# A change to a kernel

A Trainium2 kernel in raw Bass. Each change is traced through the code before it is run; then its result is given, and at the end why.

## The inputs

From the reference program:

~~~python
kernel_name = 'mk_hybrid_d1_jaxref_r8_2a3c00'
~~~

The reference program's inputs, by name, type and shape:

~~~text
L0_attn_a_x: float32 [8, 512, 128]
L0_attn_a_w_qkv: float32 [384, 128]
L0_attn_a_w_proj: float32 [128, 128]
L0_attn_a_b_proj: float32 [128]
L0_attn_b_W_in: float32 [772, 128]
L0_attn_b_conv_w: float32 [512, 4]
L0_attn_b_conv_b: float32 [512]
L0_attn_b_dt_bias: float32 [4]
L0_attn_b_A_log: float32 [4]
L0_attn_b_D: float32 [4]
L0_attn_b_norm_w: float32 [256]
L0_attn_b_W_out: float32 [128, 256]
L0_ffn_scale: float32 [128]
L0_ffn_gate_w: float32 [16, 128]
L0_ffn_gate_b: float32 [16]
L0_ffn_mlp1_w: float32 [16, 256, 128]
L0_ffn_mlp1_b: float32 [16, 256]
L0_ffn_mlp2_w: float32 [16, 128, 128]
L0_ffn_mlp2_b: float32 [16, 128]
~~~

## The kernel

This version passes the check below. Parts that the changes do not touch are left out, as marked.

~~~python
from contextlib import ExitStack
import numpy as np
import concourse.bass as bass
from concourse import mybir
F32 = mybir.dt.float32
F32R = mybir.dt.float32r
BF16 = mybir.dt.bfloat16
ALU = mybir.AluOpType
ACT = mybir.ActivationFunctionType
AX = mybir.AxisListType
P = 128
NB = 8
SEQ = 512
NT = SEQ // P
D = 128
NE = 16
TOPK = 4
I = 128
HEAD = 8
LN_EPS = 1e-5
ALPHA = 1.702
LIMIT = 7.0
CONV_W = 4
NH = 4
HD = 64
DI = NH * HD
NJ = 4
PARTS = 3
PSTEP = 32
LOWEST = -3.0e38
PE_TILES = (0, 1)
DVE_TILES = (2, 3)
def build(nc, x, w_qkv, w_proj, b_proj, W_in, conv_w, conv_b, dt_bias, A_log, Dskip, norm_w, W_out,
          ffn_scale, gate_w, gate_b, mlp1_w, mlp1_b, mlp2_w, mlp2_b, out):
    with ExitStack() as ctx:
        def sb(name, shape, dt=F32):
            return ctx.enter_context(nc.sbuf_tensor(name, shape, dt))
        def sem(name):
            return ctx.enter_context(nc.semaphore(name))
        X = sb("X", [P, NB, NT, D])
        ffn_hi = sb("ffn_hi", [P, NB, SEQ], F32R)
        ffn_lo = sb("ffn_lo", [P, NB, SEQ], F32R)
        route = sb("route", [PARTS * PSTEP, NB, SEQ], BF16)
        ident = sb("ident", [P, P])
# ... lines 45 to 47 left out
        after = sb("after", [P, P])
# ... lines 49 to 54 left out
        vec_row = sb("vec_row", [1, 160])
        scale_col = sb("scale_col", [P, 1])
        w1_rows = sb("w1_rows", [P, NE, D])
        w2_rows = sb("w2_rows", [P, NE, I])
        b1_rows = sb("b1_rows", [NE, 2 * I])
        b2_rows = sb("b2_rows", [PARTS * PSTEP, D])
        a_qk = sb("a_qk", [P, D])
        vpg = sb("vpg", [P, 2 * D + NE])
        wvT, wpT, gateT = vpg[:, 0:D], vpg[:, D:2 * D], vpg[:, 2 * D:]
        vecs = sb("vecs", [P, 160])
        w1_hi = sb("w1_hi", [P, NE, I], F32R)
        w1_lo = sb("w1_lo", [P, NE, I], F32R)
        w2_hi = sb("w2_hi", [P, NE, D], F32R)
        w2_lo = sb("w2_lo", [P, NE, D], F32R)
        b1T = sb("b1T", [P, NE])
        b2_parts = sb("b2_parts", [PARTS * PSTEP, PARTS, D], BF16)
        ln1_st = sb("ln1_st", [P, NT, 6])
        ln1_mv = sb("ln1_mv", [P, NT, 2])
# ... lines 73 to 79 stand in the diff
        t0 = sb("t0", [P, NT, D])
        tT = sb("tT", [P, SEQ])
# ... lines 82 to 87 left out
        in_rows = sb("in_rows", [P, 6, D])
        dt_rows = sb("dt_rows", [NH, D])
        out_rows = sb("out_rows", [P, DI])
        conv_taps = sb("conv_taps", [P, NJ, CONV_W])
        col_rows = sb("col_rows", [NJ + 2, P])
        cols = sb("cols", [P, NJ + 2])
        conv_bias, norm_col = cols[:, 0:NJ], cols[:, NJ:]
        tapT = sb("tapT", [P, len(PE_TILES), CONV_W, P])
        bcT = sb("bcT", [P, len(DVE_TILES), P])
        zT = sb("zT", [P, DI])
        dtT = sb("dtT", [P, NH])
        outT = sb("outT", [P, 2, D])
        skip_diag = sb("skip_diag", [P, 2, P])
        neg_A = sb("neg_A", [P, NH])
        with ExitStack() as stage:
            def own(name, shape, dt=F32):
# ... lines 104 to 111 stand in the diff
            neg_max = own("neg_max", [P, NT])
            row_sum = own("row_sum", [P, NT])
            row_rec = own("row_rec", [P, NT])
        with ExitStack() as stage:
            NR = 4
            act_ring = own("act_ring", [P, 2, SEQ])
            s_ring = own("s_ring", [P, 2, SEQ])
            s_hi = own("s_hi", [P, NR, SEQ], F32R)
            s_lo = own("s_lo", [P, NR, SEQ], F32R)
# ... lines 121 to 126 stand in the diff
            dt_tmp = own("dt_tmp", [P, 7, NT * NH])
# ... lines 128 to 131 left out
            tap_rows = segs
# ... lines 133 to 147 left out
            gT = own("gT", [P, 2, SEQ])
        ps = ctx.enter_context(nc.psum_tensor("ps", [P, 8, 512], F32))
        def bank(i):
            return ps[:, i, :]
# ... lines 152 to 157 stand in the diff
        prep_sb = sem("prep_sb")
        prep2_ps = sem("prep2_ps")
        prep2_sb = sem("prep2_sb")
        prep2_hi = sem("prep2_hi")
        b2_split = sem("b2_split")
        stored = sem("stored")
# ... lines 164 to 168 left out
        VB, VG, VDT, VA, VD = 0, D, D + NE, D + NE + NH, D + NE + 2 * NH
# ... lines 170 to 172 left out
        S1 = {n: sem("attn_" + n) for n in (
            "stats", "aggr", "rstd", "xn", "xnT_ps", "xnT", "q_ps", "q", "v_ps", "v", "scores", "max", "probs",
            "pT_ps", "pT", "o_ps", "rec", "o", "y_ps", "xb", "x1")}
# ... lines 176 to 179 left out
        R1 = router_sems("router1_")
# ... lines 181 to 185 left out
        M = {n: sem("ssm_" + n) for n in (
            "stats", "aggr", "rstd", "xn", "uT_ps", "uT", "cv_ps", "tap", "conv", "raw", "xs", "z_ps", "z_raw", "zs", "dt_ps", "dt_x",
            "dt_m", "dt_u", "log", "dt", "a", "dk_ps", "decay", "ramp", "cb_ps", "cb", "xb_ps", "xb", "seg_ps", "segs",
            "gram", "end", "xw", "st_ps", "state_d", "state", "y_ps", "y_off", "y", "g", "sq", "rms", "gn", "gT_ps",
            "gT", "o_ps", "x")}
        w_ssm = sem("w_ssm")
        taps_ready = sem("taps_ready")
        prep3_ps = sem("prep3_ps")
        prep3_sb = sem("prep3_sb")
        block = ctx.enter_context(nc.Block())
        PREP3 = 9
        PH = len(PE_TILES)
        def wait(eng, s, value):
# ... lines 199 to 219 stand in the diff
        @block.sync
        def _(eng):
            eng.dma_start(X[:, 0, :, :], x[0].rearrange("(p r) d -> p r d", r=NT)).then_inc(x_first, 16)
# ... lines 223 to 231 stand in the diff
            eng.dma_start(b1_rows[:, :], mlp1_b).then_inc(w_ffn, 16)
            eng.dma_start(in_rows[:, :, :], W_in[0:6 * P].rearrange("(m p) d -> p m d", p=P)).then_inc(w_ssm, 16)
            eng.dma_start(dt_rows[:, :], W_in[6 * P:]).then_inc(w_ssm, 16)
            eng.dma_start(out_rows[:, :], W_out).then_inc(w_ssm, 16)
            eng.dma_start(conv_taps[:, :, :], conv_w.rearrange("(j p) w -> p j w", p=P)).then_inc(w_ssm, 16)
            eng.dma_start(col_rows[0:NJ, :], conv_b.rearrange("(j p) -> j p", p=P)).then_inc(w_ssm, 16)
# ... lines 238 to 246 left out
        def _(eng):
# ... lines 248 to 295 left out
            def router_stash(R, b):
                eng.wait_ge(R["t"], b + 1).then_inc(gate_pool, 1)
                eng.wait_ge(R["t_hi"], b + 1).then_inc(gate_pool, 1)
                eng.tensor_tensor(ffn_lo[:, b, :], tT[:, :], ffn_hi[:, b, :].bitcast(F32),
                                  ALU.subtract).then_inc(R["stash"], 1)
            def ln1_chain(b):
                wait(eng, S1["aggr"], NT * b + NT)
                wait(eng, S1["xn"], NT * b)
                eng.tensor_tensor(ln1_ve[:, :], ln1_mv[:, :, 1], eps4[:, :], ALU.add).then_inc(S1["rstd"], 1)
                wait(eng, S1["rstd"], 2 * b + 1)
# ... lines 306 to 324 stand in the diff
                eng.tensor_tensor(ln1_ve[:, :], ln1_mv[:, :, 1], eps4[:, :], ALU.add).then_inc(M["rstd"], 1)
                wait(eng, M["rstd"], 2 * b + 1)
                eng.tensor_tensor(ln1_rs[:, :], ln1_ve[:, :], mhalf4[:, :], ALU.pow).then_inc(M["rstd"], 1)
            def ramps(b, par, c):
# ... lines 329 to 364 left out
            def step(i, odd, first, second, third, fourth):
# ... lines 366 to 385 left out
                if first:
                    ramps(i + 1, 1 - odd, 0)
                    ramps(i + 1, 1 - odd, 1)
                if second:
                    gate(i, odd, 3)
                    rms(i, 3)
# ... lines 392 to 427 stand in the diff
                wait(eng, R["stash"], b)
                eng.activation(tT[:, :], bank(at), ACT.Copy, scale=scale_col[:, 0:1]).then_inc(R["t"], 1)
                eng.wait_ge(R["t"], b + 1).then_inc(gate_act, 1)
                eng.activation(ffn_hi[:, b, :], tT[:, :], ACT.Copy).then_inc(R["t_hi"], 1)
            def router_exp(R, b):
                wait(eng, R["shift"], b + 1)
                wait(eng, R["em"], b)
                eng.activation(rt_tmp[:, 1, :, :], rt_tmp[:, 0, :, :], ACT.Exp).then_inc(R["exp"], 1)
            def router_out(R, b, rt_bank):
# ... lines 437 to 466 stand in the diff
            def split(F, b, e):
                wait(eng, F["s"], NE * b + e + 1)
                wait(eng, F["out"], NE * b + e + 1 - NR)
                wait(eng, F["lo"], NE * b + e + 1 - NR)
# ... lines 471 to 476 stand in the diff
                        eng.activation(act_ring[:, e % 2, :], bank(e % 4), ACT.Silu, bias=b1T[:, e:e + 1],
                                       scale=ALPHA).then_inc(F["act"], 1)
                        if e:
# ... lines 480 to 518 stand in the diff
                wait(eng, M["cv_ps"], NJ * b + k + 1)
                wait(eng, M["xs"], b)
                eng.activation(conv_acc[:, j, :], bank(6 + k), ACT.Identity, bias=conv_bias[:, j:j + 1],
                               scale=conv_taps[:, j, CONV_W - 1:CONV_W]).then_inc(M["tap"], 1)
# ... lines 523 to 638 left out
            with eng.Fori(2, NB) as b:
                ffn(F2, b, False)
            ffn(F2, NB, False, True)
# ... lines 642 to 647 stand in the diff
                for r in range(NT):
                    eng.bn_aggr(ln1_mv[:, r, :], ln1_st[:, r, :]).then_inc(S1["aggr"], 1)
            def xn_out(b):
                wait(eng, S1["rstd"], 2 * b + 2)
                wait(eng, S1["xnT_ps"], b)
# ... lines 653 to 662 stand in the diff
                    wait(eng, S1["probs"], NT * (b - 1) + r + 1)
# ... lines 664 to 676 stand in the diff
                eng.tensor_tensor(X[:, b, :, :], bank(5).rearrange("p (r d) -> p r d", r=NT), X[:, b, :, :],
                                  ALU.add).then_inc(S1["x1"], 1)
            def router_stats(R, b, before):
                eng.wait_ge(before, b + 1).then_inc(gate_dve, 1)
                for r in range(NT):
                    eng.bn_stats(rt_st[:, r, :], X[:, b, r, :]).then_inc(R["stats"], 1)
# ... lines 683 to 685 left out
            def router_norm(R, b):
                wait(eng, R["pool"], 9 * b + 9)
                wait(eng, R["t_ps"], b)
                for r in range(NT):
                    eng.tensor_scalar(t0[:, r, :], X[:, b, r, :], rt_mv[:, r, 0:1], rt_small[:, 6, r:r + 1],
                                      ALU.subtract, ALU.mult).then_inc(R["t0"], 1)
                eng.wait_ge(R["t0"], NT * b + NT).then_inc(gate_dve, 1)
                for r in range(NT):
# ... lines 694 to 699 stand in the diff
            def router_top(R, b):
                sh, ex, mk, em, rt, rest = (rt_tmp[:, k, :, :] for k in range(6))
                eng.wait_ge(R["lg"], b + 1).then_inc(gate_dve, 1)
                for r in range(NT):
                    eng.max(top8[:, r, :], logits[:, r, 0:NE]).then_inc(R["max"], 1)
                wait(eng, R["max"], NT * b + NT)
                eng.memset(top8[:, :, TOPK:], LOWEST).then_inc(R["cut"], 1)
                wait(eng, R["exp"], b)
                eng.tensor_tensor(sh, logits[:, :, 0:NE], top8[:, :, 0:1].to_broadcast([P, NT, NE]),
                                  ALU.subtract).then_inc(R["shift"], 1)
                eng.wait_ge(R["cut"], b + 1).then_inc(gate_dve, 1)
                for r in range(NT):
                    eng.match_replace(replaced[:, r, :], top8[:, r, :], logits[:, r, :], LOWEST).then_inc(R["rep"], 1)
                wait(eng, R["rep"], NT * b + NT)
                eng.tensor_tensor(mk, replaced[:, :, 0:NE], logits[:, :, 0:NE], ALU.not_equal).then_inc(R["mask"], 1)
            def router_weights(R, b):
# ... lines 716 to 727 left out
                link(eng.tensor_tensor(rt, em, rt_sum[:, 1, :].unsqueeze(2).to_broadcast([P, NT, NE]), ALU.mult))
# ... lines 729 to 731 left out
# ... lines 732 to 785 stand in the diff
                eng.tensor_tensor(s_lo[:, e % NR, :], s_ring[:, e % 2, :], s_hi[:, e % NR, :].bitcast(F32),
                                  ALU.subtract).then_inc(F["lo"], 1)
            def ffn(F, b, peeled, tail=False):
                for e in range(NE):
                    if e == 9 and (tail or not peeled):
                        wait(eng, F["back"], b)
# ... lines 792 to 804 left out
            eng.wait_ge(prep2_sb, 10)
            ffn(F1, 0, True)
            ffn(F1, 1, False)
# ... lines 808 to 823 stand in the diff
            def ssm_stats(b):
                for r in range(NT):
                    eng.bn_stats(ln1_st[:, r, :], X[:, b, r, :]).then_inc(M["stats"], 1)
# ... lines 827 to 976 left out
            with eng.Fori(2, NB) as b:
                ffn(F2, b, False)
            ffn(F2, NB, False, True)
# ... lines 980 to 1011 stand in the diff
                    wait(eng, S1["probs"], NT * b + r + 1)
# ... lines 1013 to 1032 stand in the diff
                bank_free()
                for r in range(NT):
                    mm = eng.transpose(bank(at)[:, r * P:(r + 1) * P], t0[:, r, :], ident[:, :])
                mm.then_inc(R["t_ps"], 1)
            def router_logits(R, b, lg_bank, bank_free):
                wait(eng, R["t"], b + 1)
                bank_free()
                for r in range(NT):
                    mm = eng.matmul(lg_bank[:, r * NE:(r + 1) * NE], tT[:, r * P:(r + 1) * P], gateT, start=True, stop=True)
                mm.then_inc(R["lg_ps"], 1)
            def router_parts(R, b, rt_bank, bank_free):
                wait(eng, R["lo"], b + 1)
                bank_free()
                for r in range(NT):
# ... lines 1047 to 1083 stand in the diff
                wait(eng, F["lo"], NE * b + e + 1)
                if e == 0:
                    wait(eng, F["acc_sb"], b)
# ... lines 1087 to 1113 left out
            eng.wait_ge(prep2_sb, 10)
            eng.wait_ge(b2_split, 4)
            eng.wait_ge(R1["stash"], NB)
            ffn(F1, 0, True)
            ffn(F1, 1, False)
# ... lines 1119 to 1141 stand in the diff
                wait(eng, M["z_raw"], 2 * b)
                for r in range(NT):
                    mm = eng.transpose(bank(7)[:, r * P:(r + 1) * P], xn[:, r, :], ident[:, :])
                mm.then_inc(M["uT_ps"], 1)
            def project_in(b, k):
# ... lines 1147 to 1169 stand in the diff
                wait(eng, M["a"], b + 1)
                wait(eng, M["state"], (NT - 1) * b)
                a_all = dt_a[:, par, 1, :, :].rearrange("p c h -> p (c h)")
# ... lines 1173 to 1175 left out
            def front(b, par, c):
                n = NT * b + c
                at = slice(c * P, (c + 1) * P)
# ... lines 1179 to 1306 left out
~~~

## The check

Each version is built for the chip and then run in the instruction-level simulator with its race detector on. The run must end, and the outputs must be finite and agree with the reference within bounds. A version can fail by a data race, a semaphore race, a deadlock, NaN or inf, wrong values, a read of memory that it has not written, or a refusal by the build. The simulator fills memory that was never written with NaN and refuses most reads of bytes that still belong to an earlier tile.

## Change 1, to the kernel above

~~~diff
--- before.py
+++ after.py
@@ -73,7 +73,6 @@
         ln1_ve = sb("ln1_ve", [P, NT])
         ln1_rs = sb("ln1_rs", [P, NT])
         xn = sb("xn", [P, NT, D])
-        xnT = sb("xnT", [P, SEQ])
         rt_st = sb("rt_st", [P, NT, 6])
         rt_mv = sb("rt_mv", [P, NT, 2])
         rt_small = sb("rt_small", [P, 9, NT])
@@ -104,8 +103,9 @@
                 return stage.enter_context(nc.sbuf_tensor(name, shape, dt))
             proj_rows = own("proj_rows", [P, D])
             qkv_rows = own("qkv_rows", [P, 3, D])
-            qT = own("qT", [P, SEQ])
-            v = own("v", [P, NT, D])
+            xnT = own("xnT", [P, 2, SEQ])
+            qT = own("qT", [P, 2, SEQ])
+            v = own("v", [P, 2, NT, D])
             probs = own("probs", [P, NT, SEQ])
             probsT = own("probsT", [P, NT, NT, P])
             attn = own("attn", [P, NT, D])
@@ -121,6 +121,7 @@
             acc_sb = own("acc_sb", [P, SEQ])
             b2_rest = own("b2_rest", [PARTS * PSTEP, 2, D])
         with ExitStack() as stage:
+            uT = own("uT", [P, SEQ])
             conv_acc = own("conv_acc", [P, NJ, SEQ])
             xs = own("xs", [P, 2, NJ, SEQ])
             zs = own("zs", [P, 2, NT, DI])
@@ -152,6 +153,7 @@
         x_first = sem("x_first")
         x_rest = sem("x_rest")
         w_attn = sem("w_attn")
+        w_vecs = sem("w_vecs")
         w_ffn = sem("w_ffn")
         consts = sem("consts")
         prep_ps = sem("prep_ps")
@@ -199,21 +201,15 @@
             if isinstance(value, int) and value <= 0:
                 return
             eng.wait_ge(s, value)
-        def skew(eng, step, count=NB):
-            step(-1, True, False, False)
-            step(0, True, True, False)
-            step(1, True, True, True)
-            with eng.Fori(2, count - 1) as i:
-                step(i, True, True, True)
-            step(count - 1, False, True, True)
-            step(count, False, False, True)
-        def skew_pairs(eng, step, count=NB):
+        def skew_pairs(eng, step, count=NB, tail=()):
             for i in range(-1, 3):
                 step(i, i % 2, True, i >= 0, i >= 1, i >= 2)
             with eng.Fori(3, count - 2, 2) as i:
                 step(i, 1, True, True, True, True)
                 step(i + 1, 0, True, True, True, True)
             for i in range(count - 1, count + 2):
+                if tail and i >= count:
+                    tail[i - count]()
                 step(i, i % 2, False, i < count, i <= count, True)
         def least(a, cap):
             return min(a, cap) if isinstance(a, int) else a
@@ -223,9 +219,6 @@
             eng.dma_start(qkv_rows[:, :, :], w_qkv.rearrange("(m p) d -> p m d", p=P)).then_inc(w_attn, 16)
             eng.dma_start(proj_rows[:, :], w_proj).then_inc(w_attn, 16)
             eng.dma_start(gate_rows[:, :], gate_w).then_inc(w_attn, 16)
-            for at, src in ((VB, b_proj), (VG, gate_b), (VDT, dt_bias), (VA, A_log), (VD, Dskip)):
-                eng.dma_start(vec_row[0:1, at:at + src.shape[0]], src.rearrange("(a n) -> a n", a=1)).then_inc(w_attn, 16)
-            eng.dma_start(scale_col[:, :], ffn_scale.rearrange("(p a) -> p a", a=1)).then_inc(w_attn, 16)
             eng.dma_start(X[:, 1:NB, :, :], x[1:NB].rearrange("b (p r) d -> p b r d", r=NT)).then_inc(x_rest, 16)
             eng.dma_start(w1_rows[:, :, :], mlp1_w.rearrange("e (i two) d -> i two e d", two=2)[:, 0]).then_inc(w_ffn, 16)
             eng.dma_start(w2_rows[:, :, :], mlp2_w.rearrange("e h i -> h e i")).then_inc(w_ffn, 16)
@@ -306,19 +299,21 @@
                 eng.tensor_tensor(ln1_rs[:, :], ln1_ve[:, :], mhalf4[:, :], ALU.pow).then_inc(S1["rstd"], 1)
             def add_bias(b):
                 eng.wait_ge(S1["xn"], NT * b + NT).then_inc(gate_pool, 1)
+                if isinstance(b, int) and b == 0:
+                    eng.wait_ge(prep_sb, 3)
                 eng.tensor_tensor(X[:, b, :, :], X[:, b, :, :],
                                   b_proj_all.unsqueeze(1).to_broadcast([P, NT, D]), ALU.add).then_inc(S1["xb"], 1)
             eng.wait_ge(consts, N_CONST)
-            eng.wait_ge(prep_sb, 3)
-            def step(i, first, second, third):
+            def step(i, odd, first, second, third, fourth):
+                if first:
+                    ln1_chain(i + 1)
+                if fourth:
+                    router_stash(R1, i - 2)
                 if third:
                     router_chain(R1, i - 1)
                 if first:
-                    ln1_chain(i + 1)
                     add_bias(i + 1)
-                if third:
-                    router_stash(R1, i - 1)
-            skew(eng, step)
+            skew_pairs(eng, step)
             def ssm_norm(b):
                 wait(eng, M["aggr"], NT * b + NT)
                 wait(eng, M["xn"], NT * b)
@@ -392,36 +387,50 @@
             skew_pairs(eng, step)
         @block.scalar
         def _(eng):
+            for at, src in ((VB, b_proj), (VG, gate_b), (VDT, dt_bias), (VA, A_log), (VD, Dskip)):
+                eng.dma_start(vec_row[0:1, at:at + src.shape[0]], src.rearrange("(a n) -> a n", a=1)).then_inc(w_vecs, 16)
+            eng.dma_start(scale_col[:, :], ffn_scale.rearrange("(p a) -> p a", a=1)).then_inc(w_vecs, 16)
             eng.wait_ge(prep_ps, 1)
             eng.activation(a_qk[:, :], bank(0)[:, 0:D], ACT.Copy, scale=float(HEAD) ** -0.5).then_inc(prep_sb, 1)
             eng.wait_ge(prep_ps, 2)
             eng.activation(vpg[:, :], bank(1)[:, 0:2 * D + NE], ACT.Copy).then_inc(prep_sb, 1)
             eng.wait_ge(prep_ps, 3)
             eng.activation(vecs[:, 0:VEND], bank(2)[:, 0:VEND], ACT.Copy).then_inc(prep_sb, 1)
-            def exps(b):
-                for r in range(NT):
+            def exps(b, rs):
+                for r in rs:
                     wait(eng, S1["max"], NT * b + r + 1)
                     if r == 0:
                         wait(eng, S1["rec"], b)
                     wait(eng, S1["pT_ps"], NT * (b - 1) + r + 1)
                     eng.activation(probs[:, r, :], bank(r), ACT.Exp, bias=neg_max[:, r:r + 1],
                                    accum_out=row_sum[:, r:r + 1]).then_inc(S1["probs"], 1)
-            def pT(b):
-                for r in range(NT):
+            def pT(b, rs):
+                for r in rs:
                     wait(eng, S1["pT_ps"], NT * b + r + 1)
                     wait(eng, S1["o_ps"], b)
                     eng.activation(probsT[:, r, :, :], bank(r).rearrange("k (t q) -> k t q", t=NT),
                                    ACT.Copy).then_inc(S1["pT"], 1)
-            def xnT_out(b):
+            def xnT_out(b, par):
                 wait(eng, S1["xnT_ps"], b + 1)
-                wait(eng, S1["v_ps"], b)
-                wait(eng, S1["scores"], NT * b)
-                eng.activation(xnT[:, :].rearrange("d (p r) -> d r p", r=NT),
+                wait(eng, S1["v_ps"], b - 1)
+                wait(eng, S1["scores"], NT * (b - 1))
+                eng.activation(xnT[:, par, :].rearrange("d (p r) -> d r p", r=NT),
                                bank(4).rearrange("d (r p) -> d r p", r=NT), ACT.Copy).then_inc(S1["xnT"], 1)
-            def v_out(b):
+            def q_out(b, par):
+                wait(eng, S1["q_ps"], b + 1)
+                wait(eng, S1["scores"], NT * (b - 1))
+                eng.activation(qT[:, par, :], bank(4), ACT.Copy).then_inc(S1["q"], 1)
+            def v_out(b, par):
                 wait(eng, S1["v_ps"], b + 1)
-                wait(eng, S1["o_ps"], b)
-                eng.activation(v[:, :, :], bank(6).rearrange("k (t h) -> k t h", t=NT), ACT.Copy).then_inc(S1["v"], 1)
+                wait(eng, S1["o_ps"], b - 1)
+                eng.activation(v[:, par, :, :], bank(6).rearrange("k (t h) -> k t h", t=NT), ACT.Copy).then_inc(S1["v"], 1)
+            def attn_out(b):
+                wait(eng, S1["rec"], b + 1)
+                wait(eng, S1["o_ps"], b + 1)
+                wait(eng, S1["y_ps"], b)
+                for r in range(NT):
+                    eng.activation(attn[:, r, :], bank(5)[:, r * D:(r + 1) * D], ACT.Copy,
+                                   scale=row_rec[:, r:r + 1]).then_inc(S1["o"], 1)
             def router_t(R, b, at):
                 wait(eng, R["t_ps"], b + 1)
                 wait(eng, R["lg_ps"], b)
@@ -437,30 +446,52 @@
                 eng.wait_ge(R["rt_ps"], b + 1).then_inc(gate_act, 1)
                 eng.activation(route[:, b, :], rt_bank.bitcast(BF16)[0:PARTS * PSTEP, 0:SEQ],
                                ACT.Copy).then_inc(R["route"], 1)
-            def step(i, first, second, third):
-                if second:
-                    exps(i)
-                if third:
-                    router_t(R1, i - 1, 6)
-                if second:
-                    pT(i)
-                if first:
-                    xnT_out(i + 1)
-                if third:
-                    router_exp(R1, i - 1)
-                if first:
-                    v_out(i + 1)
-                if third:
-                    router_out(R1, i - 1, bank(4))
-            skew(eng, step)
-            for quad in range(NE // 4):
-                eng.wait_ge(prep2_ps, quad + 1)
-                eng.activation(w1_hi[:, 4 * quad:4 * quad + 4, :], bank(quad).rearrange("d (e i) -> d e i", e=4),
-                               ACT.Copy).then_inc(prep2_hi, 1)
-            for quad in range(NE // 4):
-                eng.wait_ge(prep2_ps, 4 + quad + 1)
-                eng.activation(w2_hi[:, 4 * quad:4 * quad + 4, :], bank(quad).rearrange("i (e h) -> i e h", e=4),
-                               ACT.Copy, scale=(LIMIT + 1.0) / ALPHA).then_inc(prep2_hi, 1)
+            def step(i, odd, first, second, third, fourth):
+                if second:
+                    exps(i, (0, 1))
+                if fourth:
+                    router_t(R1, i - 2, 7)
+                if second:
+                    exps(i, (2, 3))
+                    pT(i, range(NT))
+                if first:
+                    xnT_out(i + 1, 1 - odd)
+                if fourth:
+                    router_exp(R1, i - 2)
+                if first:
+                    q_out(i + 1, 1 - odd)
+                    v_out(i + 1, 1 - odd)
+                if second:
+                    attn_out(i)
+                if fourth:
+                    router_out(R1, i - 2, bank(7))
+            def expert_weights_1():
+                for quad in range(NE // 4):
+                    eng.wait_ge(prep2_ps, quad + 1)
+                    eng.activation(w1_hi[:, 4 * quad:4 * quad + 4, :], bank(quad).rearrange("d (e i) -> d e i", e=4),
+                                   ACT.Copy).then_inc(prep2_hi, 1)
+            def expert_weights_2():
+                for quad in range(NE // 4):
+                    eng.wait_ge(prep2_ps, 4 + quad + 1)
+                    eng.activation(w2_hi[:, 4 * quad:4 * quad + 4, :], bank(quad).rearrange("i (e h) -> i e h", e=4),
+                                   ACT.Copy, scale=(LIMIT + 1.0) / ALPHA).then_inc(prep2_hi, 1)
+                for k in range(PH):
+                    eng.wait_ge(prep3_ps, k + 1)
+                    eng.activation(tapT[:, k, :, :], bank(k).rearrange("d (w c) -> d w c", w=CONV_W),
+                                   ACT.Copy).then_inc(prep3_sb, 1)
+                eng.wait_ge(prep3_ps, PH + 1)
+                eng.activation(bcT[:, :, :], bank(2)[:, 0:2 * P].rearrange("d (j c) -> d j c", j=2),
+                               ACT.Copy).then_inc(prep3_sb, 1)
+                eng.activation(zT[:, :], bank(2)[:, 2 * P:4 * P], ACT.Copy).then_inc(prep3_sb, 1)
+                eng.wait_ge(prep3_ps, PH + 2)
+                eng.activation(dtT[:, :], bank(3)[:, 0:NH], ACT.Copy).then_inc(prep3_sb, 1)
+                eng.activation(cols[:, :], bank(3)[:, NH:NH + NJ + 2], ACT.Copy).then_inc(prep3_sb, 1)
+                eng.wait_ge(prep3_sb, PH + 4)
+                for j in range(2):
+                    eng.activation(outT[:, j, :], bank(3)[:, P * (j + 1):P * (j + 2)], ACT.Copy,
+                                   scale=norm_col[:, j:j + 1]).then_inc(prep3_sb, 1)
+                eng.activation(neg_A[:, :], vecs[:, VA:VA + NH], ACT.Exp).then_inc(prep3_sb, 1)
+            skew_pairs(eng, step, tail=(expert_weights_1, expert_weights_2))
             eng.wait_ge(prep2_ps, 9)
             eng.activation(b1T[:, :], bank(4)[:, 0:NE], ACT.Copy, scale=ALPHA).then_inc(prep2_sb, 1)
             eng.activation(top_col[:, :], limit_col[:, :], ACT.Silu, scale=ALPHA).then_inc(prep2_sb, 1)
@@ -471,6 +502,10 @@
                 eng.activation(s_hi[:, e % NR, :], s_ring[:, e % 2, :], ACT.Copy).then_inc(F["hi"], 1)
             def ffn(F, b, peeled, tail=False):
                 for e in range(NE):
+                    if e == 3 and (tail or not peeled):
+                        wait(eng, F["out"], NE * b)
+                        wait(eng, F["back"], b - 1)
+                        eng.activation(acc_sb[:, :], bank(6), ACT.Copy).then_inc(F["acc_sb"], 1)
                     if not tail:
                         wait(eng, F["h"], NE * b + e + 1)
                         wait(eng, F["s"], NE * b + e + 1 - 2)
@@ -480,39 +515,19 @@
                             split(F, b, e - 1)
                     if e == 0 and (tail or not peeled):
                         split(F, b - 1, NE - 1)
-                    if e == 3 and (tail or not peeled):
-                        wait(eng, F["out"], NE * b)
-                        wait(eng, F["back"], b - 1)
-                        eng.activation(acc_sb[:, :], bank(6), ACT.Copy).then_inc(F["acc_sb"], 1)
             eng.wait_ge(prep2_sb, 10)
             ffn(F1, 0, True)
             ffn(F1, 1, False)
             with eng.Fori(2, NB) as b:
                 ffn(F1, b, False)
             ffn(F1, NB, False, True)
-            for k in range(PH):
-                eng.wait_ge(prep3_ps, k + 1)
-                eng.activation(tapT[:, k, :, :], bank(k).rearrange("d (w c) -> d w c", w=CONV_W),
-                               ACT.Copy).then_inc(prep3_sb, 1)
-            eng.wait_ge(prep3_ps, PH + 1)
-            eng.activation(bcT[:, :, :], bank(2)[:, 0:2 * P].rearrange("d (j c) -> d j c", j=2),
-                           ACT.Copy).then_inc(prep3_sb, 1)
-            eng.activation(zT[:, :], bank(2)[:, 2 * P:4 * P], ACT.Copy).then_inc(prep3_sb, 1)
-            eng.wait_ge(prep3_ps, PH + 2)
-            eng.activation(dtT[:, :], bank(3)[:, 0:NH], ACT.Copy).then_inc(prep3_sb, 1)
-            eng.activation(cols[:, :], bank(3)[:, NH:NH + NJ + 2], ACT.Copy).then_inc(prep3_sb, 1)
-            eng.wait_ge(prep3_sb, PH + 4)
-            for j in range(2):
-                eng.activation(outT[:, j, :], bank(3)[:, P * (j + 1):P * (j + 2)], ACT.Copy,
-                               scale=norm_col[:, j:j + 1]).then_inc(prep3_sb, 1)
-            eng.activation(neg_A[:, :], vecs[:, VA:VA + NH], ACT.Exp).then_inc(prep3_sb, 1)
             eng.wait_ge(prep3_sb, PREP3)
             def u_out(b):
                 wait(eng, M["uT_ps"], b + 1)
                 wait(eng, M["cv_ps"], NJ * b)
                 wait(eng, M["dt_ps"], b)
                 wait(eng, M["z_ps"], 2 * b)
-                eng.activation(xnT[:, :].rearrange("d (p r) -> d r p", r=NT),
+                eng.activation(uT[:, :].rearrange("d (p r) -> d r p", r=NT),
                                bank(7).rearrange("d (r p) -> d r p", r=NT), ACT.Copy).then_inc(M["uT"], 1)
             def conv_first(b, k):
                 j = DVE_TILES[k]
@@ -642,6 +657,8 @@
         @block.vector
         def _(eng):
             def ln1_stats(b):
+                if isinstance(b, int) and b == 1:
+                    eng.wait_ge(x_rest, 16)
                 for r in range(NT):
                     eng.bn_stats(ln1_st[:, r, :], X[:, b, r, :]).then_inc(S1["stats"], 1)
                 eng.wait_ge(S1["stats"], NT * b + NT).then_inc(gate_dve, 1)
@@ -653,10 +670,6 @@
                 for r in range(NT):
                     eng.tensor_scalar(xn[:, r, :], X[:, b, r, :], ln1_mv[:, r, 0:1], ln1_rs[:, r:r + 1],
                                       ALU.subtract, ALU.mult).then_inc(S1["xn"], 1)
-            def q_out(b):
-                wait(eng, S1["q_ps"], b + 1)
-                wait(eng, S1["scores"], NT * b)
-                eng.tensor_copy(qT[:, :], bank(5)).then_inc(S1["q"], 1)
             def maxes(b):
                 for r in range(NT):
                     wait(eng, S1["scores"], NT * b + r + 1)
@@ -664,13 +677,8 @@
                     eng.tensor_reduce(neg_max[:, r:r + 1], bank(r), AX.X, ALU.max, negate=True).then_inc(S1["max"], 1)
             def recip(b):
                 wait(eng, S1["probs"], NT * b + NT)
+                wait(eng, S1["o"], NT * b)
                 eng.reciprocal(row_rec[:, :], row_sum[:, :]).then_inc(S1["rec"], 1)
-            def attn_out(b):
-                wait(eng, S1["rec"], b + 1)
-                wait(eng, S1["o_ps"], b + 1)
-                wait(eng, S1["y_ps"], b)
-                eng.tensor_tensor(attn[:, :, :], bank(7).rearrange("q (r h) -> q r h", r=NT),
-                                  row_rec[:, :].unsqueeze(2).to_broadcast([P, NT, D]), ALU.mult).then_inc(S1["o"], 1)
             def x1_out(b):
                 wait(eng, S1["xb"], b + 1)
                 wait(eng, S1["y_ps"], b + 1)
@@ -694,6 +702,8 @@
                     eng.tensor_scalar(X[:, b, r, :], X[:, b, r, :], rt_small[:, 7, r:r + 1], rt_small[:, 8, r:r + 1],
                                       ALU.mult, ALU.subtract).then_inc(R["xn"], 1)
             def router_lg(R, b, lg_bank):
+                if isinstance(b, int) and b == 0:
+                    eng.wait_ge(prep_sb, 3)
                 wait(eng, R["lg_ps"], b + 1)
                 eng.tensor_tensor(logits[:, :, 0:NE], lg_bank.rearrange("p (r e) -> p r e", r=NT),
                                   gate_b_all.unsqueeze(1).to_broadcast([P, NT, NE]), ALU.add).then_inc(R["lg"], 1)
@@ -732,54 +742,57 @@
                 link(eng.tensor_tensor(rest, rt, hi, ALU.subtract))
                 link(eng.tensor_copy(mid, rest))
                 eng.tensor_tensor(lo, rest, mid, ALU.subtract).then_inc(R["lo"], 1)
-            eng.wait_ge(prep_sb, 3)
             eng.wait_ge(consts, N_CONST)
             eng.wait_ge(x_first, 16)
-            def step(i, first, second, third):
+            def step(i, odd, first, second, third, fourth):
+                if first:
+                    ln1_stats(i + 1)
+                if second:
+                    maxes(i)
+                if first:
+                    xn_out(i + 1)
                 if third:
+                    x1_out(i - 1)
                     router_stats(R1, i - 1, S1["x1"])
                 if second:
-                    maxes(i)
+                    recip(i)
+                if fourth:
+                    router_lg(R1, i - 2, bank(7)[:, 0:NT * NE])
+                    router_top(R1, i - 2)
+                    router_weights(R1, i - 2)
                 if third:
                     router_norm(R1, i - 1)
-                if first:
-                    if isinstance(i, int) and i == 0:
-                        eng.wait_ge(x_rest, 16)
-                    ln1_stats(i + 1)
-                if second:
-                    recip(i)
-                if first:
-                    xn_out(i + 1)
-                if third:
-                    router_lg(R1, i - 1, bank(7)[:, 0:NT * NE])
-                    router_top(R1, i - 1)
-                if second:
-                    attn_out(i)
-                if first:
-                    q_out(i + 1)
-                if third:
-                    router_weights(R1, i - 1)
-                if second:
-                    x1_out(i)
-            skew(eng, step)
-            for quad in range(NE // 4):
-                eng.wait_ge(prep2_hi, quad + 1)
-                eng.tensor_tensor(w1_lo[:, 4 * quad:4 * quad + 4, :], bank(quad).rearrange("d (e i) -> d e i", e=4),
-                                  w1_hi[:, 4 * quad:4 * quad + 4, :].bitcast(F32), ALU.subtract).then_inc(prep2_sb, 1)
-            for quad in range(NE // 4):
-                eng.wait_ge(prep2_hi, 4 + quad + 1)
-                eng.scalar_tensor_tensor(out=w2_lo[:, 4 * quad:4 * quad + 4, :],
-                                         in0=bank(quad).rearrange("i (e h) -> i e h", e=4), scalar=(LIMIT + 1.0) / ALPHA,
-                                         in1=w2_hi[:, 4 * quad:4 * quad + 4, :].bitcast(F32), op0=ALU.mult,
-                                         op1=ALU.subtract).then_inc(prep2_sb, 1)
-            eng.wait_ge(w_ffn, 96)
-            eng.tensor_copy(b2_parts[:, 0, :], b2_rows[:, :]).then_inc(b2_split, 1)
-            eng.wait_ge(b2_split, 1)
-            eng.tensor_tensor(b2_rest[:, 0, :], b2_rows[:, :], b2_parts[:, 0, :], ALU.subtract).then_inc(b2_split, 1)
-            eng.wait_ge(b2_split, 2)
-            eng.tensor_copy(b2_parts[:, 1, :], b2_rest[:, 0, :]).then_inc(b2_split, 1)
-            eng.wait_ge(b2_split, 3)
-            eng.tensor_tensor(b2_parts[:, 2, :], b2_rest[:, 0, :], b2_parts[:, 1, :], ALU.subtract).then_inc(b2_split, 1)
+            def expert_weights_1():
+                for quad in range(NE // 4):
+                    eng.wait_ge(prep2_hi, quad + 1)
+                    eng.tensor_tensor(w1_lo[:, 4 * quad:4 * quad + 4, :], bank(quad).rearrange("d (e i) -> d e i", e=4),
+                                      w1_hi[:, 4 * quad:4 * quad + 4, :].bitcast(F32), ALU.subtract).then_inc(prep2_sb, 1)
+            def expert_weights_2():
+                for quad in range(NE // 4):
+                    eng.wait_ge(prep2_hi, 4 + quad + 1)
+                    eng.scalar_tensor_tensor(out=w2_lo[:, 4 * quad:4 * quad + 4, :],
+                                             in0=bank(quad).rearrange("i (e h) -> i e h", e=4), scalar=(LIMIT + 1.0) / ALPHA,
+                                             in1=w2_hi[:, 4 * quad:4 * quad + 4, :].bitcast(F32), op0=ALU.mult,
+                                             op1=ALU.subtract).then_inc(prep2_sb, 1)
+                eng.wait_ge(w_ffn, 96)
+                eng.tensor_copy(b2_parts[:, 0, :], b2_rows[:, :]).then_inc(b2_split, 1)
+                eng.wait_ge(b2_split, 1)
+                eng.tensor_tensor(b2_rest[:, 0, :], b2_rows[:, :], b2_parts[:, 0, :], ALU.subtract).then_inc(b2_split, 1)
+                eng.wait_ge(b2_split, 2)
+                eng.tensor_copy(b2_parts[:, 1, :], b2_rest[:, 0, :]).then_inc(b2_split, 1)
+                eng.wait_ge(b2_split, 3)
+                eng.tensor_tensor(b2_parts[:, 2, :], b2_rest[:, 0, :], b2_parts[:, 1, :], ALU.subtract).then_inc(b2_split, 1)
+                eng.wait_ge(w_ssm, 96)
+                for k, j in enumerate(PE_TILES):
+                    for w in range(CONV_W):
+                        eng.tensor_scalar(tap_rows[:, k, w, :], in_rows[:, 2 + j, :], conv_taps[:, j, w:w + 1], None,
+                                          ALU.mult).then_inc(taps_ready, 1)
+                for j in range(2):
+                    eng.tensor_tensor(skip_diag[:, j, :].rearrange("c (h p) -> c h p", h=2),
+                                      ident[:, :].rearrange("c (h p) -> c h p", h=2),
+                                      vecs[:, VD + 2 * j:VD + 2 * j + 2].unsqueeze(2).to_broadcast([P, 2, HD]),
+                                      ALU.mult).then_inc(taps_ready, 1)
+            skew_pairs(eng, step, tail=(expert_weights_1, expert_weights_2))
             def split(F, b, e):
                 wait(eng, F["hi"], NE * b + e + 1)
                 wait(eng, F["out"], NE * b + e + 1 - NR)
@@ -808,16 +821,6 @@
             with eng.Fori(2, NB) as b:
                 ffn(F1, b, False)
             ffn(F1, NB, False, True)
-            eng.wait_ge(w_ssm, 96)
-            for k, j in enumerate(PE_TILES):
-                for w in range(CONV_W):
-                    eng.tensor_scalar(tap_rows[:, k, w, :], in_rows[:, 2 + j, :], conv_taps[:, j, w:w + 1], None,
-                                      ALU.mult).then_inc(taps_ready, 1)
-            for j in range(2):
-                eng.tensor_tensor(skip_diag[:, j, :].rearrange("c (h p) -> c h p", h=2),
-                                  ident[:, :].rearrange("c (h p) -> c h p", h=2),
-                                  vecs[:, VD + 2 * j:VD + 2 * j + 2].unsqueeze(2).to_broadcast([P, 2, HD]),
-                                  ALU.mult).then_inc(taps_ready, 1)
             eng.wait_ge(prep3_sb, PREP3)
             eng.tensor_scalar(neg_A[:, :], neg_A[:, :], -1.0, None, ALU.mult).then_inc(taps_ready, 1)
             eng.wait_ge(F1["x"], NB)
@@ -980,32 +983,32 @@
         @block.tensor
         def _(eng):
             eng.wait_ge(consts, N_CONST + 1)
-            eng.wait_ge(w_attn, 9 * 16)
+            eng.wait_ge(w_attn, 3 * 16)
             eng.matmul(bank(0)[:, 0:D], qkv_rows[:, 0, :], qkv_rows[:, 1, :], start=True, stop=True).then_inc(prep_ps, 1)
             eng.transpose(bank(1)[:, 0:D], qkv_rows[:, 2, :], ident[:, :])
             eng.transpose(bank(1)[:, D:2 * D], proj_rows[:, :], ident[:, :])
             eng.transpose(bank(1)[:, 2 * D:2 * D + NE], gate_rows[:, :], ident[0:NE, 0:NE]).then_inc(prep_ps, 1)
+            eng.wait_ge(w_vecs, 6 * 16)
             eng.matmul(bank(2)[:, 0:VEND], ones[0:1, :], vec_row[0:1, 0:VEND], start=True, stop=True).then_inc(prep_ps, 1)
             eng.wait_ge(prep_sb, 3)
-            def scores(b):
+            def scores(b, par):
                 wait(eng, S1["q"], b + 1)
                 wait(eng, S1["pT"], NT * b)
                 for r in range(NT):
-                    eng.matmul(bank(r), qT[:, r * P:(r + 1) * P], xnT[:, :], start=True,
+                    eng.matmul(bank(r), qT[:, par, r * P:(r + 1) * P], xnT[:, par, :], start=True,
                                stop=True).then_inc(S1["scores"], 1)
             def xn_turn(b):
                 wait(eng, S1["xn"], NT * b + NT)
-                wait(eng, R1["route"], b - 2)
+                wait(eng, S1["q"], b)
                 for r in range(NT):
                     mm = eng.transpose(bank(4)[:, r * P:(r + 1) * P], xn[:, r, :], ident[:, :])
                 mm.then_inc(S1["xnT_ps"], 1)
-            def qv(b):
+            def qv(b, par):
                 wait(eng, S1["xnT"], b + 1)
+                eng.matmul(bank(4), a_qk[:, :], xnT[:, par, :], start=True, stop=True).then_inc(S1["q_ps"], 1)
                 wait(eng, S1["x1"], b - 1)
-                eng.matmul(bank(5), a_qk[:, :], xnT[:, :], start=True, stop=True).then_inc(S1["q_ps"], 1)
-                wait(eng, R1["t"], b - 1)
                 for t in range(NT):
-                    mm = eng.matmul(bank(6)[:, t * D:(t + 1) * D], xnT[:, t * P:(t + 1) * P], wvT, start=True, stop=True)
+                    mm = eng.matmul(bank(6)[:, t * D:(t + 1) * D], xnT[:, par, t * P:(t + 1) * P], wvT, start=True, stop=True)
                 mm.then_inc(S1["v_ps"], 1)
             def p_turn(b):
                 for r in range(NT):
@@ -1013,20 +1016,21 @@
                     for t in range(NT):
                         mm = eng.transpose(bank(r)[:, t * P:(t + 1) * P], probs[:, r, t * P:(t + 1) * P], ident[:, :])
                     mm.then_inc(S1["pT_ps"], 1)
-            def pv(b):
+            def pv(b, par, rs):
                 wait(eng, S1["v"], b + 1)
-                wait(eng, R1["lg"], b)
-                for r in range(NT):
+                wait(eng, S1["o"], NT * b)
+                for r in rs:
                     wait(eng, S1["pT"], NT * b + r + 1)
                     for t in range(NT):
-                        mm = eng.matmul(bank(7)[:, r * D:(r + 1) * D], probsT[:, r, t, :], v[:, t, :],
+                        mm = eng.matmul(bank(5)[:, r * D:(r + 1) * D], probsT[:, r, t, :], v[:, par, t, :],
                                         start=(t == 0), stop=(t == NT - 1))
-                mm.then_inc(S1["o_ps"], 1)
+                    if r == NT - 1:
+                        mm.then_inc(S1["o_ps"], 1)
             def project(b):
-                wait(eng, S1["o"], b + 1)
-                wait(eng, S1["q"], least(b + 2, NB))
-                for r in range(NT):
-                    mm = eng.matmul(bank(5)[:, r * D:(r + 1) * D], attn[:, r, :], wpT, start=True, stop=True)
+                wait(eng, S1["o"], NT * b + NT)
+                wait(eng, S1["v"], least(b + 2, NB))
+                for r in range(NT):
+                    mm = eng.matmul(bank(6)[:, r * D:(r + 1) * D], attn[:, r, :], wpT, start=True, stop=True)
                 mm.then_inc(S1["y_ps"], 1)
             def router_turn(R, b, at, bank_free):
                 wait(eng, R["t0"], NT * b + NT)
@@ -1047,37 +1051,55 @@
                     mm = eng.transpose(rt_bank.bitcast(BF16)[0:PARTS * PSTEP, r * P:(r + 1) * P],
                                        rt_parts[:, r, :, :].rearrange("p g e -> p (g e)"), ident_b[:, :])
                 mm.then_inc(R["rt_ps"], 1)
-            def step(i, first, second, third):
-                if second:
-                    scores(i)
+            def step(i, odd, first, second, third, fourth):
+                if second:
+                    scores(i, odd)
                 if third:
-                    router_turn(R1, i - 1, 6, lambda: wait(eng, S1["v"], least(i + 1, NB)))
+                    project(i - 1)
+                if fourth:
+                    router_turn(R1, i - 2, 7, lambda: wait(eng, R1["route"], i - 2))
                 if second:
                     p_turn(i)
                 if first:
                     xn_turn(i + 1)
-                if third:
-                    router_logits(R1, i - 1, bank(7), lambda: wait(eng, S1["o"], i))
-                if second:
-                    pv(i)
-                if first:
-                    qv(i + 1)
-                if second:
-                    project(i)
-                if third:
-                    router_parts(R1, i - 1, bank(4), lambda: wait(eng, S1["xnT"], least(i + 2, NB)))
-            skew(eng, step)
-            eng.wait_ge(w_ffn, 96)
-            eng.wait_ge(S1["pT"], NT * NB)
-            for quad in range(NE // 4):
-                for k in range(4):
-                    mm = eng.transpose(bank(quad)[:, k * P:(k + 1) * P], w1_rows[:, 4 * quad + k, :], ident[:, :])
-                mm.then_inc(prep2_ps, 1)
-            for quad in range(NE // 4):
-                eng.wait_ge(prep2_sb, quad + 1)
-                for k in range(4):
-                    mm = eng.transpose(bank(quad)[:, k * P:(k + 1) * P], w2_rows[:, 4 * quad + k, :], ident[:, :])
-                mm.then_inc(prep2_ps, 1)
+                if fourth:
+                    router_logits(R1, i - 2, bank(7), lambda: None)
+                if second:
+                    pv(i, odd, (0, 1))
+                if first:
+                    qv(i + 1, 1 - odd)
+                if second:
+                    pv(i, odd, (2, 3))
+                if fourth:
+                    router_parts(R1, i - 2, bank(7), lambda: wait(eng, R1["lg"], i - 1))
+            def expert_weights_1():
+                eng.wait_ge(w_ffn, 96)
+                eng.wait_ge(S1["pT"], NT * NB)
+                for quad in range(NE // 4):
+                    for k in range(4):
+                        mm = eng.transpose(bank(quad)[:, k * P:(k + 1) * P], w1_rows[:, 4 * quad + k, :], ident[:, :])
+                    mm.then_inc(prep2_ps, 1)
+            def expert_weights_2():
+                for quad in range(NE // 4):
+                    eng.wait_ge(prep2_sb, quad + 1)
+                    for k in range(4):
+                        mm = eng.transpose(bank(quad)[:, k * P:(k + 1) * P], w2_rows[:, 4 * quad + k, :], ident[:, :])
+                    mm.then_inc(prep2_ps, 1)
+                eng.wait_ge(taps_ready, PH * CONV_W)
+                eng.wait_ge(prep2_sb, NE // 2)
+                for k in range(PH):
+                    for w in range(CONV_W):
+                        mm = eng.transpose(bank(k)[:, w * P:(w + 1) * P], tap_rows[:, k, w, :], ident[:, :])
+                    mm.then_inc(prep3_ps, 1)
+                for k, j in enumerate((2 + DVE_TILES[0], 2 + DVE_TILES[1], 0, 1)):
+                    mm = eng.transpose(bank(2)[:, k * P:(k + 1) * P], in_rows[:, j, :], ident[:, :])
+                mm.then_inc(prep3_ps, 1)
+                eng.transpose(bank(3)[:, 0:NH], dt_rows[:, :], ident[0:NH, 0:NH])
+                eng.transpose(bank(3)[:, NH:NH + NJ + 2], col_rows[:, :], ident[0:NJ + 2, 0:NJ + 2])
+                for j in range(2):
+                    mm = eng.transpose(bank(3)[:, (j + 1) * P:(j + 2) * P], out_rows[:, j * P:(j + 1) * P], ident[:, :])
+                mm.then_inc(prep3_ps, 1)
+            skew_pairs(eng, step, tail=(expert_weights_1, expert_weights_2))
             eng.wait_ge(R1["route"], NB)
             eng.transpose(bank(4)[:, 0:NE], b1_rows[:, 0:2 * I:2], ident[0:NE, 0:NE]).then_inc(prep2_ps, 1)
             def ffn_out(F, b, e):
@@ -1119,23 +1141,10 @@
             with eng.Fori(2, NB) as b:
                 ffn(F1, b, False)
             ffn(F1, NB, False, True)
-            eng.wait_ge(taps_ready, PH * CONV_W)
             eng.wait_ge(F1["act"], NE * NB)
             eng.wait_ge(F1["s"], NE * NB)
             eng.wait_ge(F1["acc_sb"], NB)
             eng.wait_ge(F1["x"], NB)
-            for k in range(PH):
-                for w in range(CONV_W):
-                    mm = eng.transpose(bank(k)[:, w * P:(w + 1) * P], tap_rows[:, k, w, :], ident[:, :])
-                mm.then_inc(prep3_ps, 1)
-            for k, j in enumerate((2 + DVE_TILES[0], 2 + DVE_TILES[1], 0, 1)):
-                mm = eng.transpose(bank(2)[:, k * P:(k + 1) * P], in_rows[:, j, :], ident[:, :])
-            mm.then_inc(prep3_ps, 1)
-            eng.transpose(bank(3)[:, 0:NH], dt_rows[:, :], ident[0:NH, 0:NH])
-            eng.transpose(bank(3)[:, NH:NH + NJ + 2], col_rows[:, :], ident[0:NJ + 2, 0:NJ + 2])
-            for j in range(2):
-                mm = eng.transpose(bank(3)[:, (j + 1) * P:(j + 2) * P], out_rows[:, j * P:(j + 1) * P], ident[:, :])
-            mm.then_inc(prep3_ps, 1)
             eng.wait_ge(prep3_sb, PREP3)
             def u_turn(b):
                 wait(eng, M["xn"], NT * b + NT)
@@ -1147,23 +1156,23 @@
                 wait(eng, M["uT"], b + 1)
                 if k == 0:
                     wait(eng, R2["t"], b - 2)
-                eng.matmul(bank(6 + k), bcT[:, k, :], xnT[:, :], start=True, stop=True).then_inc(M["cv_ps"], 1)
+                eng.matmul(bank(6 + k), bcT[:, k, :], uT[:, :], start=True, stop=True).then_inc(M["cv_ps"], 1)
             def conv(b, k):
                 wait(eng, M["conv"], 6 * b + 3 * (k + 1))
                 for s in range(CONV_W):
-                    mm = eng.matmul(bank(6 + k)[:, s:], tapT[:, k, CONV_W - 1 - s, :], xnT[:, 0:SEQ - s],
+                    mm = eng.matmul(bank(6 + k)[:, s:], tapT[:, k, CONV_W - 1 - s, :], uT[:, 0:SEQ - s],
                                     start=(s == 0), stop=(s == CONV_W - 1), skip_group_check=True)
                 mm.then_inc(M["cv_ps"], 1)
             def z_proj(b, k):
                 wait(eng, M["raw"], 2 * b + k + 1)
                 for c in range(2):
-                    mm = eng.matmul(bank(6 + k)[:, c * DI:(c + 1) * DI], xnT[:, (2 * k + c) * P:(2 * k + c + 1) * P], zT[:, :],
+                    mm = eng.matmul(bank(6 + k)[:, c * DI:(c + 1) * DI], uT[:, (2 * k + c) * P:(2 * k + c + 1) * P], zT[:, :],
                                     start=True, stop=True)
                 mm.then_inc(M["z_ps"], 1)
             def dt_proj(b):
                 wait(eng, M["state"], (NT - 1) * (b - 1) + 1)
                 for c in range(NT):
-                    mm = eng.matmul(bank(4)[:, c * NH:(c + 1) * NH], xnT[:, c * P:(c + 1) * P], dtT[:, :],
+                    mm = eng.matmul(bank(4)[:, c * NH:(c + 1) * NH], uT[:, c * P:(c + 1) * P], dtT[:, :],
                                     start=True, stop=True)
                 mm.then_inc(M["dt_ps"], 1)
             def decay_sums(b, par):
~~~

### Trace

1. The hunks in order.
- `xnT` leaves the persistent set. It becomes `[P, 2, SEQ]` in the attention stage, with `qT` and `v` also doubled. `uT` is new in the SSM stage.
- `w_vecs` is new. `skew` is removed, and `skew_pairs` gains `tail`.
- Sync: six small DMAs move to the scalar queue on `w_vecs`.
- GpSimd: four-stage step, `add_bias` waits `prep_sb` 3 at b=0.
- Scalar: `exps`/`pT` take `rs`. `q_out` and `attn_out` arrive from Vector. `q_out` reads bank 4 and `attn_out` reads bank 5. Expert and SSM weight evacuations move to the tails, and the `acc_sb` copy moves earlier in `ffn`.
- Vector: `q_out` and `attn_out` go, `recip` gains a wait on `o`, steps are reordered, and weight splits move to the tails.
- Tensor: q goes to bank 4, pv to bank 5, project to bank 6, the router to bank 7. Tap and `in_rows` transposes move to the tail, and reads of `xnT` become `uT`.

2. Vector bytes. `scale_col` is read by `router_t` on Scalar. Is it loaded by then? Scalar waits `prep_ps` 3, and Tensor's third increment follows `eng.wait_ge(w_vecs, 6 * 16)`. Six DMAs of 16 give 96, and the wait is for the full total, so all have landed. `w_attn` keeps three DMAs (qkv, proj, gate) = 48 = `3 * 16`. Vector's early wait for `prep_sb` is replaced by the one in `router_lg` at b=0, and GpSimd's by the one in `add_bias` at b=0. The unrolled steps pass Python ints there, so both tests fire.

3. `x_rest`. `ln1_stats(1)` runs in step 0 and now waits 16 before reading `X[:, 1]`. It closes.

4. Double buffers. For b=2, `xnT_out` writes slot 0 after `v_ps` ≥ 1 and `scores` ≥ 4, that is, after batch 0 has been consumed. q of batch 0 was read before v of batch 0 on the same in-order Tensor queue. `qT` slot 0 waits `scores` ≥ 4, and `v` slot 0 waits `o_ps` ≥ 1. Parity: step 0 has odd=0, so batch 1 is written to slot 1, and step 1 reads slot 1. These agree.

5. Bank 4. `xn_turn(b)` waits `q` ≥ b, so q of batch b-1 has been evacuated. The q matmul waits `xnT` ≥ b+1, so the transposes have been read. Closed.

6. Deadlock in the first trips. Step 0 on Tensor: scores(0), p_turn(0), xn_turn(1), pv(0, rows 0-1), qv(1) with `x1` ≥ 0, pv(0, rows 2-3). Scalar: exps, pT, xnT_out(1), q_out(1), v_out(1), attn_out(0). `attn_out(0)` needs `rec` 1 and `o_ps` 1, and both arrive. Step 1: project(0) needs `o` 4 and `v` 2, both produced in Scalar's step 0. `qv(2)` needs `x1` 1, and Vector's `x1_out(0)` needs `y_ps` 1, which project(0) gives earlier in that Tensor step. No cycle appears.

7. Banks 5 and 6, followed through to their readers. `project` now reads `mm = eng.matmul(bank(6)[:, r * D:(r + 1) * D], attn[:, r, :], wpT, ...)` and then increments `y_ps`. Who reads y? `x1_out` waits `xb` and `y_ps`. The next lines lie outside every hunk: the hunk that starts at old line 664 has 13 lines and ends at the `y_ps` wait, line 676. The printed line after it is `eng.tensor_tensor(X[:, b, :, :], bank(5).rearrange("p (r d) -> p r d", r=NT), X[:, b, :, :],`. It still reads bank 5, which now holds the pv output. So `X` receives the unnormalised attention product rather than the projection, and nothing ever reads y in bank 6.

8. Is that read of bank 5 at least ordered against the next pv? Take `x1_out(0)` in Vector's step 1 and `pv(1, rows 0-1)` in Tensor's step 1, which writes `bank(5)[:, 0:256]`. pv(1) waits `v` ≥ 2 (Scalar, step 0), `o` ≥ 4 (`attn_out(0)`, Scalar, step 0) and `pT` ≥ 5 and 6.
- Those `pT` copies follow p_turn(1), which follows `probs`, which follow `max` from `maxes(1)`.
- On Vector, `maxes(1)` precedes `x1_out(0)` in the step. So does `xn_out(2)`, which `xn_turn(2)` waits for.
- `exps(1)` also waits `rec` ≥ 1, which is `recip(0)` in step 0.

None of these comes after `x1_out(0)`.

9. Does Tensor's wait on `x1` help? `wait(eng, S1["x1"], b - 1)` stands in `qv(2)`, between the q and v matmuls, after pv(1, rows 0-1) has been issued. It protects bank 6, where v is written, and comes too late for rows 0-1 in bank 5. It orders only rows 2-3. `x1_out(0)` reads all 512 columns, so columns 0:256 are read by Vector and written by Tensor with no path between them.

10. The middle trips repeat it. At step i, `router_turn(i-2)` waits `t0` of batch i-2, which comes from Vector's step i-1, before `x1_out(i-1)`. `router_logits(i-2)` needs `t` of the same older batch. Neither adds the missing path. The Trainium skill's PSUM page says that a Tensor write and a Vector access of one bank and quadrant at once is a collision, with no arbitration by the hardware. At i=8 there is no pv, so the last trip has only the wrong operand.

11. Tails, briefly. `expert_weights_1` uses banks 0-3 after `pT` 32. On Vector, `expert_weights_2` writes `b2_rest` and `tap_rows`, which may overlay attention buffers. That is after `x1_out(7)`, hence after project(7), the last Tensor reader. `prep3_sb` counts 2+2+2+2+1 = 9 = `PREP3`. `taps_ready` 8 is met by the tap products. The exact overlap with `segs` cannot be formed because its lines are left out.

12. The `acc_sb` copy now precedes the activation at e=3. It waits on `F["out"]` at NE*b. The Tensor lines around that accumulator are partly left out, so the move is not judged.

13. Weighing. Two consequences come from one mismatch: project writes bank 6 while `x1_out` reads bank 5. The values would be wrong on any schedule. The unordered pair, `x1_out(i-1)` reading and pv(i, rows 0-1) writing bank 5, is met already at step 1, while the simulator is running and long before any output is compared. The forecast is a data race on PSUM bank 5, with wrong values behind it.

Verdict before the run: it fails with a data race (chance of passing: 3 in 100).

### Result

The version failed with a data race.

~~~text
PsumBankConflict: PSUM bank conflict (core 0): PE WRITE(ps) and the earlier DVE READ(ps) both use PSUM bank 5, partitions 0-31, and nothing orders them: the earlier instruction is DVE instruction #46 and engine PE is only synchronized with DVE instructions through #45.
Prior Instruction I-3155 : DVE TensorTensor wait:S[attn_y_ps]>=1 out=[dt.float32@X_set:[[4096, 128], [1, 512]]] in=[dt.float32@ps_set+2560:[[4096, 128], [1, 512]], dt.float32@X_set:[[4096, 128], [1, 512]]] op=AluOpType.add  update:S[attn_x1]++1
Current Instruction I-6338 :  PE Matmult wait:S[attn_pT]>=5 out=[dt.float32@ps_set+2560:[[4096, 128], [1, 128]]] in=[dt.float32@v_set+512:[[1024, 128], [1, 128]], dt.float32@probsT_set:[[2048, 128], [1, 128]]] start_tensor_calc=True stop_tensor_calc=False tile_size=(128, 128) tile_position=(0, 0) 
~~~

## Trying a fix

Steps 7 to 10 found this fault: DVE #46 is `x1_out(0)`, reading bank 5 after `attn_y_ps` ≥ 1; the PE Matmult waiting `attn_pT` ≥ 5 is row 0 of `pv(1, ...)`. PE knows DVE only through #45. `x1_out` must read bank 6, where `project` now writes.

~~~diff
--- before.py
+++ after.py
@@ -683,5 +683,5 @@
                 wait(eng, S1["xb"], b + 1)
                 wait(eng, S1["y_ps"], b + 1)
-                eng.tensor_tensor(X[:, b, :, :], bank(5).rearrange("p (r d) -> p r d", r=NT), X[:, b, :, :],
+                eng.tensor_tensor(X[:, b, :, :], bank(6).rearrange("p (r d) -> p r d", r=NT), X[:, b, :, :],
                                   ALU.add).then_inc(S1["x1"], 1)
             def router_stats(R, b, before):
~~~

`x1_out(i-1)` now reads the projection in bank 6. The v matmuls of `qv(i+1)` wait for `x1` ≥ i before overwriting it, and `project` waits for `v_out`. Bank 5 is left to `pv` and `attn_out`, closed by `o`. No count changes. The remaining risk is a hidden fault in the tails, where `b2_rest` and `tap_rows` may overlap, or in the moved `acc_sb` copy; their surroundings are partly left out. Chance of passing: 87 in 100.

The patched version passed the check.

The pass shows that moving the operand of `x1_out` to bank 6 was enough for the check, in simulation alone; the patched version was not run on a chip. The patch cures the fault: `X` now receives the projection, and the existing `x1` wait orders the read before the v matmul. It adds no wait and gives up no part of the change. Moving `project` back to bank 5 would need its own order against `pv`.

## Why change 1 failed

The rule that decides the case is that two engines' accesses to one PSUM bank and quadrant must be ordered, and that a reader must name the bank its producer writes. The first half is on the Trainium skill's PSUM page.

In the kernel before the change `project` wrote bank 5, `pv` wrote bank 7, and the next bank-5 writer, the q matmul, came after `wait(eng, S1["x1"], b - 1)`.

The kernel would be wrong on a chip too: `X` would receive the pv product instead of the projection, and where the two accesses meet in time, the PSUM page says that the colliding read mostly gets wrong data and an error is raised (not run).

The trace in hindsight. Steps 7 to 9 decided it and hold: the `bank(5)` operand outside every hunk was found, then the missing order for rows 0 and 1. The recounts hold too: `w_attn` 48, `w_vecs` 96, `PREP3` 9, `taps_ready` 8. The wrong values are a second effect of the same mismatch; the patched version removes both effects, and the failing run stopped before any values were compared. Step 11's overlay with `segs` and step 12's accumulator rested on left-out lines. The patched version keeps both moves, which settles those doubts for the simulator alone.

To carry over. When a change moves matmul results between PSUM banks, match every reader, including those in lines just outside the diff, to the new bank, and check that each bank's next writer is ordered after that reader, by a wait on it or through a chain of waits and queue order.
